# A change to a kernel

A Trainium2 kernel in Tile for eight cores. Each change is traced through the code before it is run; then its result is given, and at the end why.

## The inputs

From the reference program:

~~~python
kernel_name = 'mk_adj_preln_d2_adj_r2_8fb99b'
~~~

The reference program's inputs, by name, type and shape, before any split over the cores:

~~~text
x: bfloat16 [2048, 256]
adj: bfloat16 [2048, 2048]
L0_gnn_W_sa: bfloat16 [256, 256]
L0_gnn_a_sa: bfloat16 [1, 512]
L0_gnn_W_gcnb: bfloat16 [256, 256]
L0_gnn_b_gcnb: bfloat16 [256]
L0_gnn_Wa: bfloat16 [1, 512]
L0_gnn_ba: bfloat16 [1]
L0_gnn_Wb: bfloat16 [1, 512]
L0_gnn_bb: bfloat16 [1]
L1_gnn_weight: bfloat16 [256, 256]
L1_gnn_bias: bfloat16 [256]
L1_gnn_node_w: bfloat16 [256, 1]
L1_gnn_edge_w: bfloat16 [256, 256]
~~~

## The kernel

This version passes the check below.

~~~python
from concourse import mybir
from concourse.masks import make_identity
A = mybir.AluOpType
F = mybir.ActivationFunctionType
E = mybir.EngineType
f32 = mybir.dt.float32
bf = mybir.dt.bfloat16
X = mybir.AxisListType.X
NEG = -9000000000000000.0
def input_shard_spec():
    eight = ("core_a", "core_b", "hbm")
    return {"x": (eight, None), "adj": (eight, None)}
def kernel(tc, ins, outs):
    with tc.manual_schedule(engines={E.PE, E.DVE, E.Activation, E.Pool, E.SP}):
        emit(tc, ins, outs)
def emit(tc, ins, outs):
    nc = tc.nc
    out = outs[0]
    V, S, G, T = nc.vector, nc.scalar, nc.gpsimd, nc.tensor
    sp, ac = nc.sync, nc.scalar
    with tc.sbuf_pool(name="sb", bufs=1) as sb, tc.sbuf_pool(name="wk", bufs=2) as wk, tc.psum_pool(
        name="ps", bufs=1
    ) as ps:
        def bank(b, shape, dt, name):
            return ps.tile(list(shape), dt, name=name, offset=2048 * b)
        def late(dma, after):
            tc.add_manual_dep(
                dma.ins,
                after.ins.name,
                mybir.DependencyInfo(mybir.DependencyClass.Sync, mybir.DependencyReason.DATA),
                reason="keep the DMA engines free for the exchange",
            )
        sra = sb.tile([128, 8, 2], f32, name="sra")
        h0a = [sb.tile([128, 8, 256], bf, name=f"h0a{t}") for t in range(2)]
        hwa = [sb.tile([128, 8, 258], bf, name=f"hwa{t}") for t in range(2)]
        kTa = [sb.tile([128, 8, 256], bf, name=f"kTa{t}") for t in range(2)]
        supa = [sb.tile([128, 8, 129], f32, name=f"supa{t}") for t in range(2)]
        oa = [sb.tile([128, 8, 256], bf, name=f"oa{t}") for t in range(2)]
        xb = sb.tile([128, 2, 256], bf, name="xb")
        sp.dma_start(out=xb[:], in_=ins["x"][:, :].rearrange("(t p) d -> p t d", p=128))
        Wsa = sb.tile([128, 2, 256], bf, name="Wsa")
        sp.dma_start(out=Wsa[:], in_=ins["L0_gnn_W_sa"][:, :].rearrange("(k p) h -> p k h", p=128))
        rowA = sb.tile([4, 128], bf, name="rowA")
        sp.dma_start(out=rowA[:], in_=ins["L0_gnn_a_sa"][:, :].rearrange("o (r c) -> (o r) c", c=128))
        adj = sb.tile([128, 2, 2048], bf, name="adj")
        adjv = ins["adj"][:, :].rearrange("(t p) j -> p t j", p=128)
        for h in range(2):
            sp.dma_start(out=adj[:, :, h * 1024 : h * 1024 + 1024], in_=adjv[:, :, h * 1024 : h * 1024 + 1024])
        rowB = sb.tile([10, 128], bf, name="rowB")
        sp.dma_start(out=rowB[0:4, :], in_=ins["L0_gnn_Wa"][:, :].rearrange("o (r c) -> (o r) c", c=128))
        sp.dma_start(out=rowB[4:8, :], in_=ins["L0_gnn_Wb"][:, :].rearrange("o (r c) -> (o r) c", c=128))
        sp.dma_start(out=rowB[8:10, :], in_=ins["L1_gnn_node_w"][:, :].rearrange("(r c) o -> (r o) c", c=128))
        brow = sb.tile([128, 258], bf, name="brow")
        G.memset(brow[:], 0.0)
        row0 = sb.tile([128, 128], bf, name="row0")
        G.memset(row0[:], 0.0)
        G.memset(row0[0:1, :], 1.0)
        sp.dma_start(out=brow[0:1, 0:256], in_=ins["L0_gnn_b_gcnb"][:].unsqueeze(0))
        sp.dma_start(out=brow[0:1, 256:257], in_=ins["L0_gnn_ba"][:].unsqueeze(0))
        sp.dma_start(out=brow[0:1, 257:258], in_=ins["L0_gnn_bb"][:].unsqueeze(0))
        half = sb.tile([128, 2], f32, name="half")
        V.memset(half[:], -0.5)
        ones = sb.tile([128, 128], bf, name="ones")
        V.memset(ones[:], 1.0)
        onesf = sb.tile([128, 128], f32, name="onesf")
        V.memset(onesf[:], 1.0)
        tbl = sb.tile([128, 2], f32, name="tbl")
        S.activation(tbl[:], half[:], F.Exp)
        idn = sb.tile([128, 128], bf, name="idn")
        make_identity(nc, idn[:])
        cc_ctx = tc.collective(
            replica_groups=[list(range(8))],
            shared_outs=[t[:] for t in (sra, *h0a, *hwa, *kTa, *supa, *oa)],
            sems=11,
        )
        with cc_ctx as cc:
            def bcast(i, dst, src):
                inc = cc.remote_dma_broadcast_einops(dst, src, remote_sem=cc.sems[i], repeat="R p f -> S p R f")
                cc.wait_inc(cc.sems[i], inc, acquire=[dst])
                return cc.last_trigger
            def spin(dst, n):
                for _ in range(n):
                    T.matmul(dst, lhsT=ones[:], rhs=ones[:, 0:1].to_broadcast([128, 256]), start=True, stop=True)
            warm = bank(0, [128, 512], f32, "warm")
            spin(warm[:, 0:256], 11)
            st = sb.tile([128, 2, 6], f32, name="st")
            mv = sb.tile([128, 2, 2], f32, name="mv")
            ve = sb.tile([128, 2], f32, name="ve")
            r0 = sb.tile([128, 2], f32, name="r0")
            for t in range(2):
                V.bn_stats(st[:, t], xb[:, t])
            for t in range(2):
                V.bn_aggr(mv[:, t], st[:, t])
            V.tensor_scalar(ve[:], mv[:, :, 1], 1e-5, None, A.add)
            G.tensor_tensor(r0[:], ve[:], half[:], A.pow)
            hc = sb.tile([128, 2, 256], f32, name="hc")
            h0 = sb.tile([128, 2, 256], bf, name="h0")
            for t in range(2):
                V.tensor_scalar(hc[:, t], xb[:, t], mv[:, t, 0:1], 0.0, A.subtract, A.max)
            wtp = [bank(1 + 4 * hk, [128, 256], bf, f"wtp{hk}") for hk in range(2)]
            WsT = sb.tile([128, 2, 256], bf, name="WsT")
            for hk in range(2):
                for dk in range(2):
                    T.transpose(wtp[hk][:, dk * 128 : dk * 128 + 128], Wsa[:, dk, hk * 128 : hk * 128 + 128], idn[:])
                S.copy(WsT[:, hk], wtp[hk][:])
            ctp = bank(2, [128, 4], bf, "ctp")
            T.transpose(ctp[:], rowA[:], idn[0:4, 0:4])
            colA = sb.tile([128, 4], bf, name="colA")
            V.tensor_copy(colA[:], ctp[:])
            spin(warm[:, 0:256], 3)
            wrp = bank(3, [128, 256], f32, "wrp")
            for hk in range(2):
                T.matmul(
                    wrp[:],
                    lhsT=colA[:, 2 + hk : 3 + hk].to_broadcast([128, 128]),
                    rhs=WsT[:, hk],
                    start=hk == 0,
                    stop=hk == 1,
                )
            wlp = bank(6, [128, 2], f32, "wlp")
            for dk in range(2):
                for hk in range(2):
                    T.matmul(
                        wlp[:, dk : dk + 1],
                        lhsT=WsT[:, hk, dk * 128 : dk * 128 + 128],
                        rhs=colA[:, hk : hk + 1],
                        start=hk == 0,
                        stop=hk == 1,
                    )
            adjT = sb.tile([128, 16, 256], bf, name="adjT")
            adp = []
            def adj_tr(q):
                adp.append(bank((4, 1, 6, 7)[q], [128, 4, 256], bf, f"adp{q}"))
                for jj in range(4):
                    J = 2 * (4 * (q % 2) + jj) + q // 2
                    for t in range(2):
                        T.transpose(adp[q][:, jj, t * 128 : t * 128 + 128], adj[:, t, J * 128 : J * 128 + 128], idn[:])
            S.activation(h0[:, 0], hc[:, 0], F.Copy, scale=r0[:, 0:1])
            V.tensor_scalar(h0[:, 1], hc[:, 1], r0[:, 1:2], None, A.mult)
            raw = sb.tile([128, 2], f32, name="raw")
            srm = sb.tile([128, 2], f32, name="srm")
            whi = sb.tile([128, 2], bf, name="whi")
            wlo = sb.tile([128, 2], bf, name="wlo")
            for t in range(2):
                junk = wk.tile([128, 256], f32, name="junk")
                V.tensor_tensor_reduce(junk[:], hc[:, t], wrp[:], 1.0, 0.0, A.mult, A.add, raw[:, t : t + 1])
                if t == 0:
                    V.tensor_copy(whi[:], wlp[:])
            V.tensor_tensor(wlo[:], wlp[:], whi[:], A.subtract)
            V.tensor_tensor(srm[:], raw[:], r0[:], A.mult)
            bcast(0, sra[:], srm[:])
            for t in range(2):
                bcast(1 + t, h0a[t][:], h0[:, t])
            htp = bank(2, [128, 2, 256], bf, "htp")
            for t in (1, 0):
                for k in range(2):
                    T.transpose(htp[:, k, t * 128 : t * 128 + 128], h0[:, t, k * 128 : k * 128 + 128], idn[:])
            hT = sb.tile([128, 2, 256], bf, name="hT")
            S.copy(hT[:], htp[:])
            adj_tr(0)
            slp = bank(5, [128, 256], f32, "slp")
            n = 0
            for k in range(2):
                for w in (whi, wlo):
                    T.matmul(slp[:], lhsT=w[:, k : k + 1].to_broadcast([128, 128]), rhs=hT[:, k], start=n == 0, stop=n == 3)
                    n += 1
            bjo = sb.tile([128, 2], f32, name="bjo")
            S.activation(bjo[:], srm[:], F.Exp, scale=-0.01)
            slb = sb.tile([128, 256], f32, name="slb")
            S.copy(slb[:], slp[:])
            V.tensor_copy(adjT[:, 0:4], adp[0][:])
            hwp = bank(3, [128, 2, 256], f32, "hwp")
            for t in range(2):
                for k in range(2):
                    T.matmul(hwp[:, t], lhsT=hT[:, k, t * 128 : t * 128 + 128], rhs=Wsa[:, k], start=k == 0, stop=k == 1)
            adj_tr(1)
            ctb = bank(0, [128, 10], bf, "ctb")
            colB = sb.tile([128, 10], bf, name="colB")
            T.transpose(ctb[:], rowB[:], idn[0:10, 0:10])
            slc = bank(4, [128, 2], f32, "slc")
            for t in range(2):
                n = 0
                for k in range(2):
                    for w in (whi, wlo):
                        T.matmul(
                            slc[:, t : t + 1],
                            lhsT=hT[:, k, t * 128 : t * 128 + 128],
                            rhs=w[:, k : k + 1],
                            start=n == 0,
                            stop=n == 3,
                        )
                        n += 1
            adj_tr(2)
            adj_tr(3)
            hw = sb.tile([128, 2, 258], bf, name="hw")
            for c in range(2):
                G.tensor_copy(hw[:, :, 256 + c], bjo[:])
            for t in range(2):
                mark = S.activation(hw[:, t, 0:256], hwp[:, t], F.Copy, scale=bjo[:, t : t + 1])
            S.copy(colB[:], ctb[:])
            epb = sb.tile([128, 2], f32, name="epb")
            S.activation(epb[:], slc[:], F.Exp, scale=0.01)
            Wgx = sb.tile([128, 2, 258], bf, name="Wgx")
            late(sp.dma_start(out=Wgx[:, :, 0:256], in_=ins["L0_gnn_W_gcnb"][:, :].rearrange("(k p) h -> p k h", p=128)), mark)
            Ew = sb.tile([128, 2, 256], bf, name="Ew")
            sp.dma_start(out=Ew[:], in_=ins["L1_gnn_edge_w"][:, :].rearrange("(k p) h -> p k h", p=128))
            Wt = sb.tile([128, 2, 256], bf, name="Wt")
            sp.dma_start(out=Wt[:], in_=ins["L1_gnn_weight"][:, :].rearrange("(k p) h -> p k h", p=128))
            biasb = sb.tile([128, 256], bf, name="biasb")
            sp.dma_start(out=biasb[:], in_=ins["L1_gnn_bias"][:].partition_broadcast(128))
            ET = sb.tile([128, 16, 256], bf, name="ET")
            BIG = 1.0e9
            nms, zts = [], []
            def nm_g(g):
                nm = wk.tile([128, 4, 256], bf, name="nm")
                V.tensor_scalar(nm[:], adjT[:, g * 4 : g * 4 + 4], 0.0, BIG, A.is_equal, A.mult)
                nms.append(nm)
                zts.append(wk.tile([128, 4, 256], f32, name="zt", bufs=3))
            def sr_col(g, jj):
                return sra[:, 4 * (g % 2) + jj, g // 2 : g // 2 + 1]
            def z_g(g, lo, hi):
                for jj in range(lo, hi):
                    V.scalar_tensor_tensor(zts[g][:, jj], slb[:], sr_col(g, jj), nms[g][:, jj], A.add, A.max)
            zps = {}
            def z_pool_a(g, jj):
                zps[g] = wk.tile([128, 256], f32, name="zp")
                G.tensor_scalar(zps[g][:], slb[:], sr_col(g, jj), 0.0, A.add, A.max)
            def z_pool_b(g, jj):
                G.tensor_tensor(zts[g][:, jj], zps[g][:], nms[g][:, jj], A.add)
            def exp_g(g, lo=0, hi=4):
                S.activation(ET[:, g * 4 + lo : g * 4 + hi], zts[g][:, lo:hi], F.Exp, scale=-0.99)
            agg = [None, None]
            TT = sb.tile([128, 2, 256], bf, name="TT")
            def t_mm(ti, g):
                t = g // 2
                if g == 0:
                    agg[ti] = bank((0, 3)[ti], [128, 2, 128], f32, f"agg{ti}")
                for rr in range(4):
                    for k in range(2):
                        T.matmul(
                            agg[ti][:, k],
                            lhsT=h0a[t][:, 4 * (g % 2) + rr, k * 128 : k * 128 + 128],
                            rhs=adjT[:, g * 4 + rr, ti * 128 : ti * 128 + 128],
                            start=g == 0 and rr == 0 and k == 0,
                            stop=g == 3 and rr == 3 and k == 1,
                        )
            def t_ev(ti):
                S.copy(TT[:, :, ti * 128 : ti * 128 + 128], agg[ti][:])
            xbps = []
            def xb_bias(t):
                xbp = bank((2, 5)[t], [128, 258], f32, f"xbp{t}")
                xbps.append(xbp)
                T.matmul(xbp[:], lhsT=row0[:], rhs=brow[:], start=True, stop=False)
                for k in range(2):
                    T.matmul(
                        xbp[:, 256:258],
                        lhsT=hT[:, k, t * 128 : t * 128 + 128],
                        rhs=colB[:, 2 + k : 7 + k : 4],
                        start=False,
                        stop=False,
                    )
            xa = [None, None]
            def u_mm(ti, g):
                if g == 0:
                    xa[ti] = bank((1, 4)[ti], [128, 257], f32, f"xa{ti}")
                for rr in range(4):
                    T.matmul(
                        xa[ti][:],
                        lhsT=ET[:, g * 4 + rr, ti * 128 : ti * 128 + 128],
                        rhs=hwa[g // 2][:, 4 * (g % 2) + rr, 0:257],
                        start=g == 0 and rr == 0,
                        stop=g == 3 and rr == 3,
                    )
            def xb_mm(t):
                for k in range(2):
                    T.matmul(xbps[t][:], lhsT=TT[:, k, t * 128 : t * 128 + 128], rhs=Wgx[:, k], start=False, stop=k == 1)
            atts, xbss = [], []
            def att_t(t):
                att = sb.tile([128, 2], f32, name=f"att{t}")
                S.activation(att[:], xbps[t][:, 256:258], F.Tanh, scale=0.5)
                S.activation(att[:], att[:], F.Copy, scale=0.5, bias=0.5)
                atts.append(att)
                xbs = sb.tile([128, 256], f32, name=f"xbs{t}")
                S.activation(xbs[:], xbps[t][:, 0:256], F.Copy, scale=att[:, 1:2])
                xbss.append(xbs)
            nm_g(0)
            z_pool_a(1, 3)
            for t in range(2):
                bcast(3 + 7 * t, hwa[t][:], hw[:, t])
            z_g(0, 0, 1)
            V.tensor_copy(adjT[:, 4:8], adp[1][:])
            z_g(0, 1, 2)
            nm_g(1)
            z_g(0, 2, 4)
            xb_bias(0)
            xb_bias(1)
            t_mm(0, 0)
            t_mm(0, 1)
            z_pool_b(1, 3)
            z_pool_a(2, 3)
            S.copy(adjT[:, 8:12], adp[2][:])
            exp_g(0)
            S.copy(adjT[:, 12:16], adp[3][:])
            z_g(1, 0, 2)
            nm_g(2)
            z_g(1, 2, 3)
            t_mm(1, 0)
            t_mm(1, 1)
            z_pool_b(2, 3)
            z_pool_a(3, 3)
            exp_g(1)
            z_g(2, 0, 2)
            nm_g(3)
            z_g(2, 2, 3)
            t_mm(0, 2)
            t_mm(0, 3)
            z_pool_b(3, 3)
            t_ev(0)
            exp_g(2)
            z_g(3, 0, 3)
            u_mm(0, 0)
            u_mm(0, 1)
            exp_g(3, 0, 2)
            exp_g(3, 2, 4)
            V.tensor_scalar(epb[:], epb[:], 1e-5, None, A.mult)
            for k in range(2):
                V.tensor_copy(Wgx[:, k, 256:258], colB[:, k : 5 + k : 4])
            nmask = sb.tile([128, 2, 2048], bf, name="nmask")
            V.tensor_scalar(nmask[:, 0], adj[:, 0], 0.0, -NEG, A.is_le, A.mult)
            xh = sb.tile([128, 2, 256], f32, name="xh")
            V.tensor_scalar(xh[:], xb[:], 0.5, None, A.add)
            t_mm(1, 2)
            xb_mm(0)
            att_t(0)
            u_mm(0, 2)
            u_mm(0, 3)
            t_mm(1, 3)
            t_ev(1)
            etp = bank(6, [128, 2, 256], bf, "etp")
            for hk in range(2):
                for dk in range(2):
                    T.transpose(etp[:, hk, dk * 128 : dk * 128 + 128], Ew[:, dk, hk * 128 : hk * 128 + 128], idn[:])
            EwT = sb.tile([128, 2, 256], bf, name="EwT")
            u_mm(1, 0)
            u_mm(1, 1)
            xb_mm(1)
            S.copy(EwT[:], etp[:])
            u_mm(1, 2)
            u_mm(1, 3)
            M = sb.tile([128, 2, 256], bf, name="M")
            mps = bank(7, [128, 512], f32, "mps")
            def m_mm():
                for dk in range(2):
                    for hk in range(2):
                        T.matmul(
                            mps[:, dk * 256 : dk * 256 + 256],
                            lhsT=EwT[:, hk, dk * 128 : dk * 128 + 128],
                            rhs=EwT[:, hk],
                            start=hk == 0,
                            stop=hk == 1,
                        )
            x1 = sb.tile([128, 2, 256], f32, name="x1")
            x1b = sb.tile([128, 2, 256], f32, name="x1b")
            lgo = sb.tile([128, 2], f32, name="lgo")
            h1 = sb.tile([128, 2, 256], bf, name="h1")
            h1T = sb.tile([128, 2, 2, 128], bf, name="h1T")
            gT = sb.tile([128, 2, 2, 128], bf, name="gT")
            sup = [sb.tile([128, 129], f32, name=f"sup{t}") for t in range(2)]
            y = sb.tile([128, 2, 256], f32, name="y")
            th = sb.tile([128, 2, 256], f32, name="th")
            st1 = sb.tile([128, 2, 6], f32, name="st1")
            mv1 = sb.tile([128, 2, 2], f32, name="mv1")
            ve1 = sb.tile([128, 2], f32, name="ve1")
            r1 = sb.tile([128, 2], f32, name="r1")
            c1 = sb.tile([128, 2, 256], f32, name="c1")
            ca = sb.tile([128, 2], f32, name="ca")
            ra = sb.tile([128, 2], f32, name="ra")
            def tail_y(t):
                V.scalar_tensor_tensor(y[:, t], xa[t][:, 0:256], ca[:, t : t + 1], xbss[t][:], A.mult, A.add)
                S.activation(th[:, t], y[:, t], F.Tanh, scale=0.5)
            def tail_x(t):
                V.scalar_tensor_tensor(x1[:, t], th[:, t], 0.5, xh[:, t], A.mult, A.add)
            def tail_b(t):
                V.bn_stats(st1[:, t], x1[:, t])
            def tail_a(t):
                V.bn_aggr(mv1[:, t], st1[:, t])
            def tail_v(t):
                V.tensor_scalar(ve1[:, t : t + 1], mv1[:, t, 1:2], 1e-5, None, A.add)
                G.tensor_tensor(r1[:, t : t + 1], ve1[:, t : t + 1], half[:, 0:1], A.pow)
            def tail_m(t):
                V.tensor_scalar(c1[:, t], x1[:, t], mv1[:, t, 0:1], 0.0, A.subtract, A.max)
            def tail_h(t):
                V.tensor_scalar(h1[:, t], c1[:, t], r1[:, t : t + 1], None, A.mult)
                h1p = bank((0, 1)[t], [128, 2, 128], bf, f"h1p{t}")
                for k in range(2):
                    T.transpose(h1p[:, k], h1[:, t, k * 128 : k * 128 + 128], idn[:])
                return h1p
            def tail_t(t, h1p):
                (S.copy if t == 0 else V.tensor_copy)(h1T[:, t], h1p[:])
                bcast(4 + t, kTa[t][:], h1T[:, t].rearrange("p k i -> p (k i)"))
            def tail_c(t, i):
                if i == 0:
                    V.tensor_scalar(ra[:, t : t + 1], atts[t][:, 0:1], 1e-30, None, A.max)
                elif i == 1:
                    V.reciprocal(ra[:, t : t + 1], ra[:, t : t + 1])
                elif i == 2:
                    V.scalar_tensor_tensor(
                        ca[:, t : t + 1], xa[t][:, 256:257], epb[:, t : t + 1], ra[:, t : t + 1], A.add, A.mult
                    )
                else:
                    V.reciprocal(ca[:, t : t + 1], ca[:, t : t + 1])
            def tail_g(t):
                gp = bank(3, [128, 2, 128], f32, f"gp{t}")
                for dk in range(2):
                    for k in range(2):
                        T.matmul(gp[:, dk], lhsT=M[:, k, dk * 128 : dk * 128 + 128], rhs=h1T[:, t, k], start=k == 0, stop=k == 1)
                S.activation(gT[:, t], gp[:], F.Copy, scale=-1.0)
            def tail_s(t):
                sup_p = bank(6 + t, [128, 257], f32, f"supp{t}")
                for k in range(2):
                    T.matmul(sup_p[:, 0:256], lhsT=h1T[:, t, k], rhs=Wt[:, k], start=k == 0, stop=k == 1)
                for k in range(2):
                    T.matmul(sup_p[:, 256:257], lhsT=h1T[:, t, k], rhs=colB[:, 8 + k : 9 + k], start=k == 0, stop=k == 1)
                S.copy(sup[t][:, 0:128].bitcast(bf), sup_p[:, 0:256])
                S.copy(sup[t][:, 128:129], sup_p[:, 256:257])
                S.copy(lgo[:, t : t + 1], sup_p[:, 256:257])
            lgo = sb.tile([128, 2], f32, name="lgo")
            idle = bank(2, [128, 512], f32, "idle")
            m_mm()
            for i in range(4):
                tail_c(0, i)
            tail_y(0)
            att_t(1)
            V.tensor_scalar(nmask[:, 1], adj[:, 1], 0.0, -NEG, A.is_le, A.mult)
            tail_x(0)
            tail_b(0)
            S.copy(M[:], mps[:].rearrange("p (k d) -> p k d", k=2))
            tail_a(0)
            tail_v(0)
            tail_c(1, 0)
            tail_m(0)
            tail_c(1, 1)
            tail_c(1, 2)
            spin(idle[:, 0:256], 4)
            hp0 = tail_h(0)
            tail_c(1, 3)
            tail_t(0, hp0)
            tail_y(1)
            tail_x(1)
            tail_b(1)
            spin(idle[:, 0:256], 2)
            tail_a(1)
            tail_v(1)
            tail_m(1)
            tail_g(0)
            tail_s(0)
            bcast(6, supa[0][:], sup[0][:])
            spin(idle[:, 0:256], 6)
            mx = sb.tile([128, 2, 2], f32, name="mx")
            sm = sb.tile([128, 2, 2], f32, name="sm")
            sm2 = sb.tile([128, 1], f32, name="sm2")
            na = sb.tile([128, 2], f32, name="na")
            eps, ems, Ps, pts, PTs = {}, {}, {}, {}, {}
            o_ps = {}
            def l1_e(t, c, part=range(4)):
                if part[0] == 0:
                    eps[t, c] = bank((4, 0)[t], [128, 2, 512], f32, f"ep{t}{c}")
                for i in part:
                    q, k = divmod(i, 2)
                    T.matmul(
                        eps[t, c][:, q],
                        lhsT=gT[:, t, k],
                        rhs=kTa[c][:, q * 4 : q * 4 + 4, k * 128 : k * 128 + 128],
                        start=k == 0,
                        stop=k == 1,
                    )
            def l1_max(t, c):
                em = wk.tile([128, 1024], f32, name="em", bufs=4)
                mk = nmask[:, t].rearrange("p (r u i) -> p r u i", u=2, i=128)[:, :, c]
                V.tensor_tensor_reduce(
                    em[:].rearrange("p (r i) -> p r i", i=128),
                    eps[t, c][:].rearrange("p q (r i) -> p (q r) i", i=128),
                    mk,
                    1.0,
                    3.0e38,
                    A.add,
                    A.min,
                    mx[:, t, c : c + 1],
                )
                ems[t, c] = em
            def l1_exp(t, c, i=0, pieces=1):
                if i == 0:
                    Ps[t, c] = wk.tile([128, 1024], bf, name="P", bufs=4)
                w = 1024 // pieces
                S.activation(
                    Ps[t, c][:, i * w : i * w + w],
                    ems[t, c][:, i * w : i * w + w],
                    F.Exp,
                    scale=-1.0,
                    bias=mx[:, t, c : c + 1],
                    accum_out=sm2[:] if i else sm[:, t, c : c + 1],
                )
            def l1_tr(t, c, lo=0, hi=8):
                if lo == 0:
                    pts[t, c] = bank(2 + t, [128, 8, 128], bf, f"pt{t}{c}")
                for r in range(lo, hi):
                    T.transpose(pts[t, c][:, r], Ps[t, c][:, r * 128 : r * 128 + 128], idn[:])
            def l1_pt(t, c):
                PT = wk.tile([128, 8, 128], bf, name="PT", bufs=4)
                V.tensor_tensor(PT[:], pts[t, c][:], adjT[:, c * 8 : c * 8 + 8, t * 128 : t * 128 + 128], A.mult)
                PTs[t, c] = [PT[:, r] for r in range(8)]
            def l1_last(t, c):
                PTs[t, c] = []
                for h in range(2):
                    pt = bank((3, 4)[h], [128, 4, 128], bf, f"ptl{h}")
                    for r in range(4):
                        T.transpose(pt[:, r], Ps[t, c][:, h * 512 + r * 128 : h * 512 + r * 128 + 128], idn[:])
                    PT = sb.tile([128, 4, 128], bf, name=f"PTl{h}")
                    V.tensor_tensor(PT[:], pt[:], adjT[:, c * 8 + h * 4 : c * 8 + h * 4 + 4, t * 128 : t * 128 + 128], A.mult)
                    PTs[t, c] += [PT[:, r] for r in range(4)]
                    yield
            def l1_av(t, c, lo=0, hi=8):
                if lo == 0:
                    o_ps[t, c] = bank({(0, 0): 6, (1, 0): 7, (0, 1): 5, (1, 1): 1}[t, c], [128, 256], f32, f"ops{t}{c}")
                sv = supa[c][:, :, 0:128].bitcast(bf)
                for r in range(lo, hi):
                    T.matmul(o_ps[t, c][:], lhsT=PTs[t, c][r], rhs=sv[:, r], start=r == 0, stop=r == 7)
            lg = sb.tile([128, 2, 8], f32, name="lg")
            lm = sb.tile([128, 1], f32, name="lm")
            gm = sb.tile([1, 1], f32, name="gm")
            ngm = sb.tile([128, 1], f32, name="ngm")
            le = sb.tile([128, 16], f32, name="le")
            ls = sb.tile([128, 1], f32, name="ls")
            oe = sb.tile([128, 2], f32, name="oe")
            lr = sb.tile([128, 1], f32, name="lr")
            idf = sb.tile([128, 128], f32, name="idf")
            G.tensor_copy(idf[:], idn[:])
            mm = sb.tile([128, 2], f32, name="mm")
            dm = sb.tile([128, 2, 2], f32, name="dm")
            wm = sb.tile([128, 2, 2], f32, name="wm")
            wsu = sb.tile([128, 2, 2], f32, name="wsu")
            den = sb.tile([128, 2], f32, name="den")
            rdn = sb.tile([128, 2], f32, name="rdn")
            wf = sb.tile([128, 2, 2], f32, name="wf")
            accs = {}
            def l1_acc(t):
                w = wf[:, t]
                accs[t] = wk.tile([128, 256], f32, name="acc")
                V.scalar_tensor_tensor(accs[t][:], o_ps[t, 0][:], w[:, 0:1], x1b[:, t], A.mult, A.add)
            def l1_out(t):
                w = wf[:, t]
                ob = wk.tile([128, 256], bf, name="ob")
                V.scalar_tensor_tensor(ob[:], o_ps[t, 1][:], w[:, 1:2], accs[t][:], A.mult, A.add)
                ov = out[:, :].rearrange("(r u p) d -> p r u d", r=8, u=2)
                bcast(8 + t, oa[t][:], ob[:])
                sp.dma_start(out=ov[:, :, t], in_=oa[t][:])
            l1_e(0, 0, range(1))
            hp1 = tail_h(1)
            tail_t(1, hp1)
            l1_e(0, 0, range(1, 3))
            tail_g(1)
            l1_e(0, 0, range(3, 4))
            tail_s(1)
            bcast(7, supa[1][:], sup[1][:])
            for t in range(2):
                G.tensor_tensor(x1b[:, t], x1[:, t], biasb[:], A.add)
            l1_max(0, 0)
            l1_exp(0, 0)
            l1_e(1, 0)
            l1_max(1, 0)
            l1_exp(1, 0)
            l1_e(0, 1)
            l1_max(0, 1)
            l1_exp(0, 1)
            def mm_t(t):
                V.tensor_tensor(mm[:, t : t + 1], mx[:, t, 0:1], mx[:, t, 1:2], A.min)
                G.tensor_tensor(dm[:, t], mx[:, t], mm[:, t : t + 1].to_broadcast([128, 2]), A.subtract)
                S.activation(wm[:, t], dm[:, t], F.Exp, scale=-1.0)
            def den_t(t):
                G.tensor_tensor(wsu[:, t], wm[:, t], sm[:, t], A.mult)
                G.tensor_tensor(den[:, t : t + 1], wsu[:, t, 0:1], wsu[:, t, 1:2], A.add)
            def wf_t(t):
                V.tensor_scalar(wf[:, t], wm[:, t], oe[:, t : t + 1], rdn[:, t : t + 1], A.mult, A.mult)
            for t in range(2):
                G.tensor_copy(lg[:, t], supa[t][:, :, 128])
            mm_t(0)
            den_t(0)
            V.reduce_max(lm[:], lg[:].rearrange("p t r -> p (t r)"), X)
            l1_tr(0, 0)
            l1_e(1, 1)
            lmp = bank(4, [1, 128], f32, "lmp")
            T.transpose(lmp[:], lm[:], idf[:])
            l1_pt(0, 0)
            V.tensor_reduce(gm[:], lmp[:], X, A.max, negate=True)
            l1_tr(1, 0)
            gmp = bank(5, [128, 1], f32, "gmp")
            T.matmul(gmp[:], lhsT=onesf[0:1, :], rhs=gm[:], start=True, stop=True)
            S.copy(ngm[:], gmp[:])
            S.activation(le[:], lg[:].rearrange("p t r -> p (t r)"), F.Exp, bias=ngm[:], accum_out=ls[:])
            S.activation(oe[:], lgo[:], F.Exp, bias=ngm[:])
            l1_max(1, 1)
            l1_exp(1, 1, 0, 2)
            l1_exp(1, 1, 1, 2)
            l1_tr(0, 1)
            lsp = bank(5, [128, 1], f32, "lsp")
            T.matmul(lsp[:], lhsT=onesf[:], rhs=ls[:], start=True, stop=True)
            l1_av(0, 0)
            l1_pt(0, 1)
            V.reciprocal(rdn[:, 0:1], den[:, 0:1])
            V.reciprocal(lr[:], lsp[:])
            V.tensor_scalar(oe[:], oe[:], lr[:], None, A.mult)
            wf_t(0)
            l1_pt(1, 0)
            mm_t(1)
            l1_acc(0)
            l1_av(0, 1)
            last = l1_last(1, 1)
            next(last)
            next(last)
            l1_av(1, 0)
            G.tensor_tensor(sm[:, 1, 1:2], sm[:, 1, 1:2], sm2[:], A.add)
            den_t(1)
            l1_out(0)
            l1_av(1, 1)
            V.reciprocal(rdn[:, 1:2], den[:, 1:2])
            wf_t(1)
            l1_acc(1)
            l1_out(1)
~~~

## The check

Each version is built for the chip and then run in the instruction-level simulator with its race detector on. The run must end, and the outputs must be finite and agree with the reference within bounds. A version can fail by a data race, a semaphore race, a deadlock, NaN or inf, wrong values, a read of memory that it has not written, or a refusal by the build. The simulator fills memory that was never written with NaN and refuses most reads of bytes that still belong to an earlier tile. Tile gives a tile its slot at its first write; tiles of one tag take their slots in the order in which the code first writes them, while other ready work may be reordered; a deadlock over slots is found when the kernel is built.

## Change 1, to the kernel above

~~~diff
--- before.py
+++ after.py
@@ -1,5 +1,7 @@
 from concourse import mybir
+from concourse.libnrt import PhysicalAddress, logical_to_physical_core_id
 from concourse.masks import make_identity
+from concourse.replica_groups import get_dma_mask_from_physical
 A = mybir.AluOpType
 F = mybir.ActivationFunctionType
 E = mybir.EngineType
@@ -78,6 +80,24 @@
                 inc = cc.remote_dma_broadcast_einops(dst, src, remote_sem=cc.sems[i], repeat="R p f -> S p R f")
                 cc.wait_inc(cc.sems[i], inc, acquire=[dst])
                 return cc.last_trigger
+            def gather(i, dst, src):
+                for arm in tc.SwitchCoreId([E.Pool], n=256):
+                    rank = arm.logical % 8
+                    cores = [
+                        logical_to_physical_core_id(arm.logical - rank + r, arm.node_id_4, trn_type="TRN2") for r in range(8)
+                    ]
+                    masks = [get_dma_mask_from_physical(c, cores[0]) for c in cores]
+                    to = PhysicalAddress.from_phys(cores[0], node_id=arm.node_id_4)
+                    cc.remote_dma(
+                        dst[:, rank],
+                        src,
+                        remote_sem=cc.sems[i],
+                        pid=to.pnc,
+                        routing_id=to.rid,
+                        dma_engine_mask=masks[rank],
+                    )
+                    if rank == 0:
+                        cc.wait_inc(cc.sems[i], sum(m.bit_count() for m in masks), acquire=[dst])
             def spin(dst, n):
                 for _ in range(n):
                     T.matmul(dst, lhsT=ones[:], rhs=ones[:, 0:1].to_broadcast([128, 256]), start=True, stop=True)
@@ -325,6 +345,8 @@
             V.tensor_scalar(epb[:], epb[:], 1e-5, None, A.mult)
             for k in range(2):
                 V.tensor_copy(Wgx[:, k, 256:258], colB[:, k : 5 + k : 4])
+            for t in range(2):
+                G.memset(oa[t][:], 0.0)
             nmask = sb.tile([128, 2, 2048], bf, name="nmask")
             V.tensor_scalar(nmask[:, 0], adj[:, 0], 0.0, -NEG, A.is_le, A.mult)
             xh = sb.tile([128, 2, 256], f32, name="xh")
@@ -552,7 +574,7 @@
                 ob = wk.tile([128, 256], bf, name="ob")
                 V.scalar_tensor_tensor(ob[:], o_ps[t, 1][:], w[:, 1:2], accs[t][:], A.mult, A.add)
                 ov = out[:, :].rearrange("(r u p) d -> p r u d", r=8, u=2)
-                bcast(8 + t, oa[t][:], ob[:])
+                gather(8 + t, oa[t][:], ob[:])
                 sp.dma_start(out=ov[:, :, t], in_=oa[t][:])
             l1_e(0, 0, range(1))
             hp1 = tail_h(1)
~~~

### Trace

1. The diff, hunk by hunk.
   - Imports: `PhysicalAddress`, `logical_to_physical_core_id` and `get_dma_mask_from_physical`.
   - New `gather(i, dst, src)`: a Pool-only switch over 256 logical cores. Each arm sends `src` to `dst[:, rank]` on `cores[0]`; only the rank 0 arm waits on `cc.sems[i]`.
   - New Pool memsets: `oa[0]` and `oa[1]`, each [128, 8, 256] bf16, zeroed after the `Wgx` column copies.
   - `l1_out`: `bcast(8 + t, ...)` becomes `gather(8 + t, ...)`, using semaphores 8 and 9. No bank, tag or tile is added.

2. Names and shapes. `arm.logical % 8` gives rank 0 for logical 0, 3 for logical 3 and 7 for logical 255. The list `cores` starts at `arm.logical - rank`: 0 for logical 3, 248 for logical 255. So `cores[0]` is the group's rank 0, and `masks[rank]` is the sender's own mask. The destination `oa[t][:, rank]` is [128, 256] bf16 and `ob` is [128, 256] bf16, so sizes and dtypes agree. Slot r receives rank r's rows, the layout that the old `R p f -> S p R f` gave. The output view `(r u p) d -> p r u d` at `[:, :, t]` is [128, 8, 256], unchanged.

3. Semaphore indices. `sems=11` allows 0 to 10. The uses are 0 (`sra`), 1 and 2 (`h0a`), 3 and 10 (`hwa`, from 3+7t), 4 and 5 (`kTa`), 6 and 7 (`supa`), 8 and 9 (`oa`). Could two exchanges meet on one semaphore? Each index has one exchange, so a different transfer cannot fill the wait for 8 or 9.

4. Semaphore count. On rank 0 the wait is `sum(m.bit_count() for m in masks)`. Each of the eight senders passes `dma_engine_mask=masks[rank]`, with the mask computed from the same pair `(c, cores[0])`. If sender 5's mask has b5 bits, rank 0 counts b5 for it. Rank 0 includes its own send through `masks[0]`. The Trainium skill says that each participating DMA engine posts a +1 after its data has landed, so the full sum means that all eight pieces are in place. How `remote_dma` counts a mask is not printed, but both sides use the same masks.

5. Does any core hang? On ranks 1 to 7 no increment of 8 or 9 arrives and no wait is issued. On rank 0 all eight increments come from straight code that each core reaches after its own `ob`. Rank 0's send is issued before its wait within the arm, so the wait cannot block its own contribution. No cycle appears: senders do not wait for anything from rank 0 after `supa`.

6. Reads of unwritten bytes. On ranks 1 to 7, `sp.dma_start(out=ov[:, :, t], in_=oa[t][:])` still runs although nothing arrives from elsewhere. Would it read NaN fill? `G.memset(oa[t][:], 0.0)` covers all 8 × 256 elements for t = 0 and 1, on SBUF, which GpSimd may write. The values are finite zeros, and the read follows the write of the same tile.

7. Race between rank 0's memset and an arriving piece. The memset writes `oa[t]` on core 0, and core 5 writes core 0's `oa[t][:, 5]` later. What orders them across cores?
   - On core 0 the Pool stream has the two memsets, then `tail_v(0)` with `G.tensor_tensor(r1[:, 0:1], ..., A.pow)`.
   - The Trainium skill has each Q7 core take Pool instructions in order, and an instruction completes only when all eight cores have finished. So the completion of `pow` implies that every core has finished its memset share.
   - `tail_h(0)` reads `r1` on Vector, so it waits for `pow`. Then come `h1T`, `bcast(4)`, `tail_s(0)`, `sup[0]` and `bcast(6)`; `tail_v(1)` leads likewise to `bcast(7)`.
   - Core 5's `ob` for t = 0 uses `o_ps[0, 0]` and `o_ps[0, 1]`, whose matmuls read `supa[0]` and `supa[1]` after waits covering all eight senders, core 0 included.
   - So core 5's gather follows core 0's memset through data. For t = 1 the chain is the same.

8. Local accesses around the gather. On a sender `oa` is written locally by the memset, then named as the destination, then read by the output DMA. The `ob` tag has `bufs=2` and is written for t = 0 and t = 1, so each has a slot and no reuse arises. On rank 0 the wait with `acquire=[dst]` precedes the output DMA in program order, and the read of `oa[t]` is tied to it by that acquire.

9. Pool neighbours of the memset. Before it stands `z_pool_b(3, 3)`, and after it the `pow` of `tail_v(0)`. Neither touches `oa`. A memset of 2048 elements per partition, twice, delays Pool by some microseconds; that costs time and does not alter data. The Vector nmask work beside it shares the SBUF port, which only blocks.

10. Values on ranks 1 to 7. Their `out` becomes zeros, where formerly every core wrote the complete result. Is that wrong? It depends on whether the check takes the output from rank 0 alone or from every core. No line printed says; `input_shard_spec` covers inputs only. The explicit zeroing keeps other cores finite, which fits a result collected at one core. On rank 0 the bytes are those of the old broadcast.

11. Weighing. Synchronisation closes: counts match by construction, the data chain orders the memset, and every byte read has been written. The riskiest new access is the remote write into rank 0's zeroed `oa`; it is closed by `G.tensor_tensor(r1..., A.pow)` feeding `bcast(4)` to `bcast(7)`. The remaining doubt is whether zeros on ranks 1 to 7 are compared; that would show as wrong values. The forecast is a pass, with that as the main alternative.

Verdict before the run: it passes the check (chance of passing: 66 in 100).

### Result

The version passed the check.

## Why change 1 passed

A near version read memory that it had not written, or went out of bounds:

~~~text
concourse.bass_interp.WorkerFailure: Worker process crashed during simulation: 2 (exit code 1), 3 (exit code 1), 4 (exit code 1), 5 (exit code 1), 6 (exit code 1), 7 (exit code 1), 8 (exit code 1)
Worker 2 raised RuntimeError: Attempt to read data for sbuf tensor oa0_114 (id: 15) accessed memory that's uninitialized
(The other workers' errors are in this exception's `raised`, and on stderr.)
~~~

From that version to this one:

~~~diff
--- before.py
+++ after.py
@@ -346,4 +346,6 @@
             for k in range(2):
                 V.tensor_copy(Wgx[:, k, 256:258], colB[:, k : 5 + k : 4])
+            for t in range(2):
+                G.memset(oa[t][:], 0.0)
             nmask = sb.tile([128, 2, 2048], bf, name="nmask")
             V.tensor_scalar(nmask[:, 0], adj[:, 0], 0.0, -NEG, A.is_le, A.mult)
~~~

The easiest break is on the seven cores that receive nothing. `gather` sends every piece to `cores[0]`, yet every core still runs `sp.dma_start(out=ov[:, :, t], in_=oa[t][:])`. On the other ranks no line but `G.memset(oa[t][:], 0.0)` writes `oa`. The near version differs only by that loop, and its message shows the effect: workers 2 to 8 crashed, and worker 2 read "sbuf tensor oa0_114" that was "uninitialized". Worker 1 is not listed; it is likely rank 0, whose `oa` the gather fills. The rule is the check's own: a version can fail by a read of memory that it has not written, as with this DMA's read of `oa`.

On rank 0 the wait is declared rather than executed: `cc.wait_inc(..., acquire=[dst])` makes that core's later accesses to `oa` wait for the count. After the switch, the output DMA is held to the largest total over the arms, rank 0's sum of mask bits, and the join pads the other ranks up to it. The new memset could also have raced with arriving pieces. It precedes `tail_v(0)` on Pool, whose `r1` leads through `h1T` to `bcast(4 + t, ...)`, and every sender's `ob` depends on the exchanges that follow.

On a chip. No chip run of this version is shown, and a pass in the simulator leaves that open.

The trace in hindsight. The forecast was right. Step 6 decided it: the memset covers the tile that the other ranks still read; the near version confirms this. Step 5 is false in "no wait is issued" on ranks 1 to 7: the output DMA stands after the join, which pads those arms to rank 0's total, so a wait exists and is met. Step 5's "Rank 0's send is issued before its wait" treats the declaration as an executed wait; it holds no engine. Step 1's "only the rank 0 arm waits" is false in the same way: that arm only announces a count, and on every rank the output DMA after the join is what waits. Step 8 omits the padding too. Step 7's order holds through the data chain, though its Pool argument leans on queue order. Step 4 guessed at how a mask is counted; the pass settles that the counts match. Step 10's doubt, zeros on the other ranks, is settled by the pass for this check.

To carry over. When a broadcast becomes a gather to one core, check every later read of the destination on the cores that no longer receive, and find the line that writes those bytes there, ordered before any remote write.
